# A change to a kernel

A Trainium2 kernel in raw Bass. Each change is traced through the code before it is run; then its result is given, and at the end why.

## The inputs

From the reference program:

~~~python
kernel_name = 'mk_recurrent_d2_jaxref_r8_34a7ce'
~~~

The reference program's inputs, by name, type and shape:

~~~text
L0_attn_x: float32 [4, 1024, 128]
L0_attn_k1: float32 [16, 128]
L0_attn_k2: float32 [16, 128]
L0_attn_k3: float32 [16, 128]
L0_attn_a1: float32 [16, 64, 1]
L0_attn_a2: float32 [16, 64, 1]
L0_attn_b1: float32 [16, 64, 1]
L0_attn_b2: float32 [16, 64, 1]
L0_attn_c: float32 [16, 64, 1]
L0_attn_value_weight: float32 [16, 128, 64]
L0_attn_output_weight: float32 [16, 128, 64]
L0_ffn_norm_w: float32 [128]
L0_ffn_w_macro: float32 [4, 128]
L0_ffn_w_micro: float32 [4, 2, 128]
L0_ffn_w1: float32 [8, 256, 128]
L0_ffn_w2: float32 [8, 128, 256]
L1_attn_rby: float32 [3]
L1_attn_Wq: float32 [128, 128]
L1_attn_bq: float32 [128]
L1_attn_Wk: float32 [128, 128]
L1_attn_bk: float32 [128]
L1_attn_Wv: float32 [128, 128]
L1_attn_bv: float32 [128]
L1_attn_Wo: float32 [128, 128]
L1_attn_bo: float32 [128]
L1_attn_ln_gamma: float32 [128]
L1_attn_ln_beta: float32 [128]
L1_ffn_wqkv: float32 [2, 128, 1536]
L1_ffn_q_scale: float32 [2, 64]
L1_ffn_k_scale: float32 [2, 64]
L1_ffn_wo: float32 [2, 512, 128]
L1_ffn_ln_g: float32 [2, 128]
L1_ffn_ln_b: float32 [2, 128]
L1_ffn_w1: float32 [2, 128, 682]
L1_ffn_b1: float32 [2, 682]
L1_ffn_w2: float32 [2, 341, 128]
L1_ffn_b2: float32 [2, 128]
~~~

## The kernel

This version passes the check below. Parts that the changes do not touch are left out, as marked.

~~~python
from contextlib import ExitStack
import numpy as np
import concourse.bass as bass
from concourse import mybir
from concourse.alu_op_type import AluOpType as ALU
ACT = mybir.ActivationFunctionType
F32 = mybir.dt.float32
BF16 = mybir.dt.bfloat16
I32 = mybir.dt.int32
AX = mybir.AxisListType.X
B, N, W = 4, 1024, 128
P = 128
T = N // P
HALF = 512
# ... lines 15 to 19 left out
NG, EPG = 4, 2
# ... lines 21 to 32 left out
MPH = 32
AHEAD = MPH + 6
CATCH_UP = 8
HL, DL, WIN = 8, 64, 64
# ... lines 37 to 42 stand in the diff
MAGIC = 1.5 * 2.0 ** 23
RSQRT_SEED = float(0x5F3759DF)
PM = 0.1 * float(np.sin(2.0 * np.pi * 0.25))
EPS_ADAPTIVE = 0.1 * float(np.sin(2.0 * np.pi * 0.5))
ENGINES = 4
def build(nc, d, out):
    with ExitStack() as ctx:
# ... lines 50 to 53 left out
        PS = ctx.enter_context(nc.psum_tensor("PS", [P, 8, HALF], F32))
        def pair(i):
            return PS[:, i:i + 2, :].rearrange("p a n -> p (a n)")
        res = {}
        for name, shape, dt in RESIDENT:
            res[name] = sb(name, [P] + list(shape), dt)
        ident, upper, ones = res["ident"], res["upper"], res["ones"]
        shift, shift_in = res["shift"], res["shift_in"]
# ... lines 62 to 69 left out
        sc = sb("sc", [P, 16])
# ... lines 71 to 73 left out
        x_in = sb("x_in", [P, T, W])
        xf = sb("xf", [P, T, W])
        s_at = sb("s_at", [P, T, W])
        zz = sb("zz", [P, T, W])
        x1 = sb("x1", [P, T, W])
        xn2 = sb("xn2", [P, T, W])
        tmp = sb("tmp", [P, T, W])
        tmp2 = sb("tmp2", [P, T, W])
        xa, s1 = s_at, zz
        xn = xn2
        xT = sb("xT", [P, N])
        st6 = sb("st6", [P, T, 6])
        mv = sb("mv", [P, T, 2])
        var = sb("var", [P, T])
        nr_y = sb("nr_y", [P, T])
        nr_t = sb("nr_t", [P, T])
# ... lines 90 to 92 left out
        def take(shape, dt=F32, at=None):
            n = int(np.prod(shape))
            words = n if dt == F32 else (n + 1) // 2
            if at is None:
                at = used[0]
                used[0] += words
            assert at + words <= 22272, (shape, at, words)
            v = arena[:, at:at + words]
            if dt == BF16:
                v = v.bitcast(BF16)
            names = " ".join(f"d{i}" for i in range(len(shape)))
            return v.rearrange(f"p ({names}) -> p {names}", **{f"d{i}": s for i, s in enumerate(shape)})
# ... lines 105 to 149 left out
        first = take([T, NG])
# ... lines 151 to 160 left out
        qkr = take([2, N], F32, at); at += 2 * N
# ... lines 162 to 171 left out
        vl = take([T, INNER])
        vz = take([T, INNER])
        ssq = take([T, 2 * HL])
        rq = take([T, 2 * HL])
        rqt = take([T, 2 * HL])
        ml = take([2, 2, 4])
        sl = take([3, 2, 4])
        rl = take([3, 2, 4])
        after = used[0]
        pl = take([3, 2, 4, KEYS])
        pt = take([2, 2, 4, P])
        olT = x_in[:].rearrange("p (q c) n -> p q c n", c=4)
        part = [take([2 * INNER], F32, after + i * 2 * INNER) for i in range(4)]
        hT = take([N], F32, after + 4 * 2 * INNER)
        flat = [v[:].rearrange("p t w -> p (t w)") for v in (tmp, x_in, s_at, tmp2)]
        qk_a = part[0:2] + flat[0:2]
# ... lines 188 to 200 stand in the diff
        S = {n: sem(n) for n in names}
        go, x_loaded, out_done, xn_tiles = sem("go"), sem("x_loaded"), sem("out_done"), sem("xn_tiles")
        S0 = {n: sem(n) for n in "w_loaded k_loaded one_set one_w dve0 act0 u_ready sn p_ps p_read2".split()}
        def stepper(eng, s):
            n = [0]
            def link(ins):
                n[0] += 1
                ins.then_inc(s, 1)
                eng.wait_ge(s, n[0])
# ... lines 210 to 230 left out
        ring_at = {v: i for i, v in enumerate(ring)}
        def ring_bank(kind, h, n):
            i = ring_at[kind, h, n]
            return i % 8 if i < MPH else 5 + i % 3
        ring_last, bank_user = [], {}
        for i, v in enumerate(ring):
            ring_last.append(bank_user.get(ring_bank(*v)))
# ... lines 238 to 243 stand in the diff
            eng.drain().then_inc(S["arrive"], 1)
            eng.wait_ge(go, b + 1)
        block = ctx.enter_context(nc.Block())
        @block.sync
        def _(sp):
            for name, _, _ in RESIDENT:
# ... lines 250 to 258 left out
            sp.dma_start(x_in[:], d["x"][0].rearrange("(t p) w -> p t w", p=P)).then_inc(x_loaded, 16)
            sp.sem_inc(S["out_gone"], 1)
            with sp.Fori(0, B) as b:
# ... lines 262 to 305 left out
                for l in range(DEPTH):
                    for t in range(T):
                        sp.wait_ge(S["vl"], l * T + t + 1)
                        if l == 0 and t == 0:
                            sp.wait_ge(S["cleared"], 3)
# ... lines 311 to 329 stand in the diff
                    if n not in l0_names:
                        sp.sem_clear(S[n])
                sp.sem_inc(go, 1)
                sp.wait_ge(out_done, b * 16 + 16)
                sp.sem_inc(S["out_gone"], 1)
            sp.wait_ge(x_loaded, 16 * (B + 1))
        @block.gpsimd
        def _(pool):
            with pool.Fori(0, B) as b:
# ... lines 339 to 351 left out
                for k in range(2 * LOOPS):
                    half = slice(T // 2 * (k % 2), T // 2 * (k % 2) + T // 2)
                    for e in range(E - 1):
# ... lines 355 to 358 left out
                        src = xn if k < 2 and e == 0 else zz
                        pool.tensor_tensor(zz[:, half], src[:, half], ym[:, m % 4], ALU.add).then_inc(S["z"], 1)
# ... lines 361 to 365 left out
                pool.memset(vz[64:P, 0], 0.0).then_inc(S["cleared"], 1)
                pool.wait_ge(S["cleared"], 3)
                for l in range(DEPTH):
                    for t in range(T + 2):
                        u = l * T + t
                        if t < T:
                            v = qk_a[u % 4]
                            pool.wait_ge(S["rotb"], u + 1)
                            pool.tensor_tensor(v, v, qk_b[u % 2], ALU.add).then_inc(S["rot"], 1)
                        if t >= 2:
                            k = u - 2
                            pool.wait_ge(S["rot"], k + 1)
                            pool.wait_ge(S["rqe"], k + 1)
                            v = qk_a[k % 4][:, INNER:].rearrange("p (h c) -> p h c", c=DL)
                            pool.tensor_tensor(v, v, bc(rq[:, t - 2, HL:], [P, HL, DL], 2), ALU.mult)\
                                .then_inc(S["qkr"], 1)
                    if l == 0:
                        pool.wait_ge(S["x2"], T)
                        pool.tensor_tensor(s1[:], s1[:], bc(gam[:], [P, T, W], 1), ALU.mult).then_inc(S["s1"], 1)
                        pool.wait_ge(S["s1"], 1)
                        pool.tensor_tensor(s1[:], s1[:], bc(res["ln_beta"][:], [P, T, W], 1), ALU.add)\
                            .then_inc(S["s1"], 1)
                    pool.wait_ge(S["xf"], (2 * l + 1) * T)
                    pool.wait_ge(S["hT"], 4 * l + 4)
                    pool.tensor_tensor(tmp2[:], xf[:], bc(res["b2f"][:, l], [P, T, W], 1), ALU.add)\
                        .then_inc(S["xb"], 1)
                meet(pool, b)
        @block.scalar
        def _(act):
# ... lines 395 to 410 left out
            with act.Fori(0, B) as b:
                link = stepper(act, S["act_step"])
                for i in range(2):
                    act.wait_ge(S["xnT_ps"], 4 * i + 4)
                    act.copy(xT[:, i * HALF:i * HALF + HALF], PS[:, 6 + i, :]).then_inc(S["xnT"], 1)
# ... lines 416 to 428 left out
                act.copy(cross3T[0:PCS * H0], PS[0:PCS * H0, 2:4, :].rearrange("p a n -> p (a n)")).then_inc(S["c3T"], 1)
                move_v(0)
                act.wait_ge(S["ab3T_ps"], 1)
                act.copy(AB3T, pair(4)).then_inc(S["ab3T"], 1)
                act.wait_ge(S["bx_ps"], 1)
                act.copy(bsb[:, 0], pair(6)).then_inc(S["bsb"], 1)
                move_v(1)
                move_v(2)
                for c in range(1, CH):
# ... lines 438 to 440 left out
                    act.copy(bsb[:, c % 2], pair(4)).then_inc(S["bsb"], 1)
# ... lines 442 to 445 left out
                for k in range(2 * LOOPS):
                    for e in range(E):
                        if k in (1, 2) and e == 3:
                            hf = (k + 1) % 2
# ... lines 450 to 452 left out
                        for c in ((0, 1, 2, 3) if e == 0 else (2 * e + 2, 2 * e + 3) if e + 1 < E else ()):
# ... lines 454 to 457 left out
                            act.activation(hs[:, n % 8], PS[:, up_bank("up", k, c), :], ACT.Silu).then_inc(S["hs"], 1)
# ... lines 459 to 467 left out
                        if k == 3 and e == 3:
                            act.wait_ge(S["z"], 3 * E)
                            act.activation(tmp[:, 0:T // 2], zz[:, 0:T // 2], ACT.Silu).then_inc(S["g0"], 1)
                act.wait_ge(S["z"], 4 * E)
                act.activation(tmp[:, T // 2:T], zz[:, T // 2:T], ACT.Silu).then_inc(S["g0"], 1)
                for i in range(2):
                    act.wait_ge(S["xaT_ps"], 4 * i + 4)
                    act.copy(xT[:, i * HALF:i * HALF + HALF], PS[:, i, :]).then_inc(S["xaT"], 1)
                for qk in range(2):
                    act.wait_ge(S["q_ps" if qk == 0 else "k_ps"], 1)
                    if qk == 0:
                        act.activation(qkf[:, 0], pair(2), ACT.Identity, bias=bqc, scale=cq).then_inc(S["qkf"], 1)
                    else:
                        act.activation(qkf[:, 1], pair(4), ACT.Identity, bias=res["bk"][:, 0:1]).then_inc(S["qkf"], 1)
                for qk in range(2):
                    act.wait_ge(S["qkf"], qk + 1)
                    act.copy(qk3[:, qk, 0], qkf[:, qk]).then_inc(S["bf1"], 1)
                for qk in range(2):
                    act.wait_ge(S["r1"], qk + 1)
                    act.copy(qk3[:, qk, 1], qkr[:, qk]).then_inc(S["bf2"], 1)
# ... lines 488 to 495 left out
                for n in range(2 * UNITS + 3):
# ... lines 497 to 501 left out
                    if n >= 16 and n % 16 == 2:
# ... lines 503 to 505 left out
                        if g and hq == 0:
                            act.wait_ge(S["on_moved"], 128 * g)
                        act.copy(on[:, HALF * hq:HALF * hq + HALF], PS[:, 4, :]).then_inc(S["on"], 1)
# ... lines 509 to 515 stand in the diff
                        u = l * T + t
                        if t >= 4:
                            k, tt = u - 4, t - 4
                            act.wait_ge(S["kq_ps"], 2 * k + 1)
                            act.copy(qT[:, :, P * tt:P * tt + P], PS[:, 6, :].rearrange("p (c n) -> p c n", c=4))\
                                .then_inc(S["kq"], 1)
                            act.wait_ge(S["kq_ps"], 2 * k + 2)
                            act.copy(kT[:, :, WIN + P * tt:WIN + P * tt + P],
                                     PS[:, 7, :].rearrange("p (c n) -> p c n", c=4)).then_inc(S["kq"], 1)
                        if t < T:
                            act.wait_ge(S["rotb"], u + 1)
                            if u >= 2:
                                act.wait_ge(S["ssq"], u - 1)
                            act.activation(qk_sq[u % 2], pair(2 * (t % 2)), ACT.Square).then_inc(S["sq"], 1)
                            act.copy(vl[:, t], PS[:, 4 + t % 2, :]).then_inc(S["vl"], 1)
                        if 2 <= t <= T and t % 2 == 0:
                            k = t - 2
                            act.wait_ge(S["ssq_ok"], u // 2)
                            act.activation(rqt[:, k:k + 2], ssq[:, k:k + 2], ACT.Sqrt).then_inc(S["rq0"], 1)
                    for u in range(T + 4):
                        n = T * l + u
                        if u < T:
                            act.wait_ge(S["ml"], n + 1)
                            if n >= 3:
                                act.wait_ge(S["pt_ps"], 2 * (n - 2))
                            for r in range(2):
                                for c in range(4):
                                    h = 2 * c + r
                                    act.activation(pl[:, n % 3, r, c], PS[:, 2 * (n % 2) + r, KEYS * c:KEYS * c + KEYS],
                                                   ACT.Exp, bias=ml[:, n % 2, r, c:c + 1], scale=rq[:, u, h:h + 1],
                                                   accum_out=sl[:, n % 3, r, c:c + 1]).then_inc(S["p_exp"], 1)
                        if 2 <= u <= T + 1:
                            m = n - 2
                            if m >= 2:
                                act.wait_ge(S["o_lps"], m - 1)
                            act.wait_ge(S["pt_ps"], 2 * m + 1)
                            act.copy(pt[:, m % 2, 0], PS[:, 4, :].rearrange("p (c n) -> p c n", c=4)).then_inc(S["pt"], 1)
                        if 3 <= u <= T + 2:
                            q = n - 3
                            act.wait_ge(S["o_lps"], q + 1)
                            if q >= 2:
# ... lines 557 to 576 stand in the diff
            dve.memset(one_f, 1.0).then_inc(S0["one_set"], 1)
            dve.memset(sc[:], 0.0).then_inc(S0["dve0"], 1)
            dve.wait_ge(S0["dve0"], 1)
            dve.wait_ge(S0["w_loaded"], 16 * len(RESIDENT))
# ... lines 581 to 583 left out
            def link(ins):
                k0[0] += 1
                ins.then_inc(S0["dve0"], 1)
                dve.wait_ge(S0["dve0"], k0[0])
# ... lines 588 to 642 left out
            def rsqrt(v, y, t_, steps=3):
                link(dve.tensor_scalar(t_.bitcast(I32), v.bitcast(I32), 1, None, ALU.logical_shift_right))
                link(dve.tensor_scalar(y.bitcast(I32), t_.bitcast(I32), -1.0, RSQRT_SEED, ALU.mult, ALU.add))
                for _ in range(steps):
# ... lines 647 to 664 stand in the diff
                                      ALU.mult, ALU.add).then_inc(done, 1)
            def layer_norm(src, dst, eps, done):
                norm_scales(src, eps)
                norm_apply(src, dst, S[done])
            dve.wait_ge(x_loaded, 16)
            norm_scales(x_in, 1e-5)
            norm_apply(x_in, xn, xn_tiles)
            with dve.Fori(0, B) as b:
                link = stepper(dve, S["dve_step"])
                def rms_scales(src, dst, ts):
                    a = slice(ts[0], ts[-1] + 1)
# ... lines 676 to 681 left out
                def rms_apply(src, dst, ts):
                    for t in ts:
                        dve.tensor_scalar(dst[:, t], src[:, t], nr_y[:, t:t + 1], None, ALU.mult).then_inc(S["xr"], 1)
# ... lines 685 to 711 left out
                    link(dve.tensor_tensor(c2, c2, bc(res["before"][:], sq4, 1), ALU.mult))
# ... lines 713 to 728 left out
                dve.wait_ge(xn_tiles, b * T + T)
# ... lines 730 to 788 left out
                def gate(hf):
                    half = slice(T // 2 * hf, T // 2 * hf + T // 2)
                    dve.wait_ge(S["g0"], hf + 1)
                    link(dve.tensor_tensor(tmp[:, half], tmp[:, half], s_at[:, half], ALU.mult))
                    link(dve.tensor_tensor(x1[:, half], x_in[:, half], tmp[:, half], ALU.add))
                    ts = range(T // 2 * hf, T // 2 * hf + T // 2)
                    norm_scales(x1, 1e-5, ts)
                    norm_apply(x1, xn2, S["xn2"], ts)
                for k in range(2 * LOOPS):
                    for e in range(E):
# ... lines 799 to 808 left out
                        if k in (1, 2):
                            nh = (k + 1) % 2
                            ts = range(T // 2 * nh, T // 2 * nh + T // 2)
# ... lines 812 to 826 left out
                dve.wait_ge(S["xn2"], T)
                dve.tensor_tensor(xa[:], xn2[:], pe_tok[:], ALU.add).then_inc(S["xa"], 1)
                for qk in range(2):
                    dve.wait_ge(S["bf1"], qk + 1)
                    dve.tensor_tensor(qkr[:, qk], qkf[:, qk], qk3[:, qk, 0], ALU.subtract).then_inc(S["r1"], 1)
# ... lines 832 to 838 left out
                for qk in range(2):
                    dve.wait_ge(S["bf2"], qk + 1)
                    dve.tensor_tensor(qk3[:, qk, 2], qkr[:, qk], qk3[:, qk, 1], ALU.subtract).then_inc(S["bf3"], 1)
# ... lines 842 to 850 left out
                for h in range(HALVES):
                    for n in range(MPH):
                        t, hf, j = n // 8, n // 2 % 2, n // 4 % 2 * 2 + n % 2
                        dve.wait_ge(S["mx_ps"], h * MPH + n + 1)
                        dve.tensor_reduce(mxp[:, h % 2, j, t, hf:hf + 1], PS[:, ring_bank("mx", h, n), :], AX, ALU.max)\
# ... lines 856 to 860 left out
                                           AX, ALU.max))
                    dve.tensor_scalar(mneg[:, h % 2], mneg[:, h % 2], -1.0, None, ALU.mult).then_inc(S["mneg"], 1)
                    if h == 0 or h == HALVES - 1:
# ... lines 864 to 877 stand in the diff
                dve.wait_ge(S["op_ps"], 1)
                dve.wait_ge(S["xab"], 1)
                link(dve.tensor_tensor(tmp.rearrange("p t w -> p (t w)"), pair(6), xa.rearrange("p t w -> p (t w)"),
                                       ALU.add))
                layer_norm(tmp, s1, epsr, "x2")
# ... lines 883 to 890 stand in the diff
                        if u >= 4:
                            dve.wait_ge(S["kq_ps"], 2 * u - 6)
                        if u >= 2:
                            dve.wait_ge(S["rot"], u - 1)
# ... lines 895 to 899 left out
                        for hf in range(2):
                            o = qk_b[u % 2].rearrange("p (q h f c) -> p q h f c", q=2, h=HL, f=2)[:, :, :, hf]
# ... lines 902 to 904 left out
                        ins.then_inc(S["rotb"], 1)
                    for t in range(T + 1):
# ... lines 907 to 909 left out
                        if t >= 1:
                            k = t - 1
                            dve.wait_ge(S["sq"], u)
                            dve.tensor_reduce(ssq[:, k], qk_sq[(u - 1) % 2].rearrange("p (h c) -> p h c", c=DL),
                                              AX, ALU.add).then_inc(S["ssq"], 1)
                        if 2 <= t and t % 2 == 0:
                            k = t - 2
                            y, v, w = rq[:, k:k + 2], ssq[:, k:k + 2], rqt[:, k:k + 2]
                            dve.wait_ge(S["ssq"], u)
                            dve.tensor_scalar(v, v, 1e-24, None, ALU.max).then_inc(S["ssq_ok"], 1)
                            dve.wait_ge(S["rq0"], u // 2)
                            link(dve.reciprocal(y, w))
                            link(dve.scalar_tensor_tensor(w, y, -0.5, y, ALU.mult, ALU.mult))
                            link(dve.tensor_tensor(w, w, v, ALU.mult))
                            dve.scalar_tensor_tensor(y, w, 1.5, y, ALU.add, ALU.mult).then_inc(S["rqe"], 2)
                    def own_half(t):
# ... lines 926 to 933 stand in the diff
                        return dve.bn_stats(st6[:, t], tmp[:, t])
                    for u in range(T + 6):
                        n = T * l + u
                        if 2 <= u <= T + 1:
                            m = n - 2
                            dve.wait_ge(S["p_exp"], 8 * (m + 1))
                            link(dve.reciprocal(rl[:, m % 3], sl[:, m % 3]))
                            v = pl[:, m % 3]
                            dve.tensor_tensor(v, v, bc(rl[:, m % 3], [P, 2, 4, KEYS], 3), ALU.mult).then_inc(S["pn"], 1)
                        if u < T:
                            sv = PS[:, 2 * (n % 2):2 * (n % 2) + 2, :].rearrange("p r (c k) -> p r c k", k=KEYS)
                            dve.wait_ge(S["s_lps"], n + 1)
                            if n >= 2:
                                dve.wait_ge(S["p_exp"], 8 * (n - 1))
                            link(dve.tensor_reduce(ml[:, n % 2], sv, AX, ALU.max))
                            dve.scalar_tensor_tensor(ml[:, n % 2], ml[:, n % 2], -1.0,
                                                     rq[:, u, 0:HL].rearrange("p (c r) -> p r c", r=2),
                                                     ALU.mult, ALU.mult).then_inc(S["ml"], 1)
                        if u >= 6:
                            t = u - 6
                            dve.wait_ge(S["ol_ps"], l * T + t + 1)
# ... lines 955 to 962 stand in the diff
                                dve.wait_ge(S["o_lps"], m - 1)
# ... lines 964 to 1000 stand in the diff
            def mm(o, w, v, start=True, stop=True, **kw):
                return pe.matmul(o, w, v, start=start, stop=stop, **kw)
            pe.wait_ge(S0["w_loaded"], 16 * len(RESIDENT))
            for i in range(2):
                for c in range(CH):
                    n = i * CH + c
                    pe.wait_ge(S0["sn"], n + 1)
                    for t in range(T):
                        ins = mm(PS[:, i, H0 * t:H0 * t + H0], sinb[:, n % 2, P * t:P * t + P], res["c_blk"][:, c],
# ... lines 1010 to 1020 stand in the diff
                transposes(xn, 6, None, "xnT_ps")
                pe.wait_ge(S["xnT"], 2)
                for t in range(T):
                    ins = mm(PS[:, 4, 48 * t:48 * t + 48], xT[:, P * t:P * t + P], res["k123"][:])
                ins.then_inc(S["lg"], 1)
                transposes(xr0, 6, "xr", "xrT_ps")
                def values(c):
                    if c:
                        pe.wait_ge(S["vsb"], c)
                    for hf in range(2):
                        ins = mm(PS[:, hf, :], res["vw"][:, P * c:P * c + P], xT[:, HALF * hf:HALF * hf + HALF])
                    ins.then_inc(S["v_ps"], 1)
                def spread(bank, at, v, c, done):
# ... lines 1034 to 1036 left out
                    ins.then_inc(S[done], 1)
# ... lines 1038 to 1045 left out
                mm(PS[:, 5, 0:T * H0], ones[:], rsum, start=False).then_inc(S["den_ps"], 1)
# ... lines 1047 to 1091 left out
                def up(k, c):
                    hf = k % 2
                    up_free(up_at["up", k, c])
                    src = xr0T if k < 2 else xT
                    mm(PS[:, up_bank("up", k, c), :], res["w1e"][:, P * c:P * c + P],
                       src[:, HALF * hf:HALF * hf + HALF]).then_inc(S["up_ps"], 1)
# ... lines 1098 to 1118 left out
                for k in range(2 * LOOPS):
                    if k >= 2:
                        pe.wait_ge(S["xrT"], k + 1)
                    for e in range(E):
                        if k in (1, 2) and e == 3:
                            up_free(up_at["xT", k + 1, 0])
                            hf = (k + 1) % 2
# ... lines 1126 to 1129 left out
                        if k in (1, 2) and e == 4:
                            up_free(up_at["rt", k + 1, 0])
                            hf = (k + 1) % 2
# ... lines 1133 to 1162 left out
                def maxima(lo, hi):
                    for m in range(lo, min(hi, MPH * HALVES), 2):
                        h, n = m // MPH, m % MPH
                        g, hq = h // 2, h % 2
                        t, hf, s = n // 8, n // 2 % 2, n // 4 % 2
# ... lines 1168 to 1186 left out
                for n in range(2 * UNITS + 3):
# ... lines 1188 to 1201 left out
                    if n >= 3:
# ... lines 1203 to 1208 left out
                        for j in range(GH):
                            c = HALF * (j % 2) + HALF // 2 * i
                            ins = mm(PS[32 * j:32 * j + 32, 4, HALF // 2 * i:HALF // 2 * i + HALF // 2],
                                     vaug[:, k, GH * (h // 2) + j], pb[:, (2 * u + j // 2) % 8, c:c + HALF // 2],
# ... lines 1213 to 1217 left out
                def out_products():
                    pe.wait_ge(S["otn"], 1)
                    for t in range(T):
                        ins = mm(PS[:, 6 + t // 4, W * (t % 4):W * (t % 4) + W], o_t[:, P * t:P * t + P], res["wo1"][:])
# ... lines 1222 to 1234 stand in the diff
                        u = l * T + t
                        if t >= 2:
                            pe.wait_ge(S["vl"], u - 1)
                        w = res["wqkv"][:, l]
                        for i, bank in enumerate((2 * (t % 2), 2 * (t % 2) + 1, 4 + t % 2)):
                            ins = mm(PS[:, bank, :], hT[:, P * t:P * t + P], w[:, HALF * i:HALF * i + HALF])
                        ins.then_inc(S["qkv_ps"], 1)
                    def kq(t):
                        u = l * T + t
                        for i in range(2):
                            pe.wait_ge(S["qkr" if i else "rot"], u + 1)
                            if u:
                                pe.wait_ge(S["kq"], 2 * u - 1 + i)
# ... lines 1248 to 1250 left out
                            ins.then_inc(S["kq_ps"], 1)
                    def scores(t):
                        n = T * l + t
                        if n >= 2:
                            pe.wait_ge(S["p_exp"], 8 * (n - 1))
                        for r in range(2):
                            for b2 in range(2):
                                first = 0 if t == 0 and b2 == 0 else 1
                                mm(PS[64 * b2:64 * b2 + 64, 2 * (n % 2) + r, :].rearrange("p (c k) -> p c k", k=KEYS),
                                   identb[64 * r:64 * r + 64, 64 * r:64 * r + 64],
                                   bc(band[64 * r:64 * r + 64, first], [64, 4, KEYS], 1), stop=False,
                                   tile_position=(64 * r, 64 * b2))
                        for c in range(4):
                            for b2 in range(2):
                                for r in range(2):
                                    rows = slice(64 * r, 64 * r + 64)
                                    w = P * t + WIN * b2
                                    ins = mm(PS[64 * b2:64 * b2 + 64, 2 * (n % 2) + r, KEYS * c:KEYS * c + KEYS],
                                             qT[rows, c, w:w + WIN], kT[rows, c, w:w + KEYS], start=False,
# ... lines 1270 to 1277 stand in the diff
                            pe.wait_ge(S["x2"], T)
                        if t >= 3:
                            kq(t - 3)
                    pe.wait_ge(S["kq"], 2 * T * (l + 1))
                    scores(0)
                    for u in range(T + 4):
# ... lines 1284 to 1286 left out
                        if 3 <= u <= T + 2:
                            m = n - 3
                            t = u - 3
                            pe.wait_ge(S["pt"], m + 1)
                            pe.wait_ge(S["ptd"], m + 1)
                            if t == 0:
                                pe.wait_ge(S["vz"], 16 * (2 * T - 1) * (l + 1))
                            if m:
                                pe.wait_ge(S["olT"], m)
# ... lines 1296 to 1302 left out
                            ins.then_inc(S["o_lps"], 1)
                        if 2 <= u <= T + 1:
                            m = n - 2
                            pe.wait_ge(S["pn"], m + 1)
                            for r in range(2):
                                if m:
                                    pe.wait_ge(S["ptd" if r else "pt"], m)
                                for c in range(4):
                                    ins = pe.transpose(PS[:, 4 + r, P * c:P * c + P], pl[:, m % 3, r, c], ident[:])
                                ins.then_inc(S["pt_ps"], 1)
                        if 4 <= u <= T + 3:
                            t = u - 4
                            q = l * T + t
                            pe.wait_ge(S["olT"], q + 1)
                            pe.wait_ge(S["xf"], 2 * T * l + t)
                            for c in range(4):
# ... lines 1319 to 1350 stand in the diff
    ("shift", (P,), F32), ("shift_in", (P,), F32), ("before", (NG, NG), F32),
    ("pos", (T,), F32), ("pe_base", (W // 2,), F32),
    ("k123", (48,), F32), ("vw", (HA,), F32), ("wo0", (CH, W), F32), ("pos_ab", (4, CH), F32), ("c_blk", (CH, H0), F32),
# ... lines 1354 to 1357 left out
    ("wqkv", (DEPTH, 3 * INNER), F32), ("qk_scale", (DEPTH, 2, 2, DL), F32), ("wol", (DEPTH, 4, W), F32),
    ("ln_g", (DEPTH,), F32), ("ln_b", (DEPTH,), F32), ("wf1", (DEPTH, 2 * HID), F32), ("wf2", (DEPTH, 3, W), F32),
    ("b1a", (DEPTH * 3,), F32), ("b1g", (DEPTH * 3,), F32), ("b2f", (DEPTH, W), F32),
]
def constants():
# ... lines 1363 to 1367 left out
    for base in (0, 64):
# ... lines 1369 to 1390 left out
    base = ((half + f(0.4 * DL)) / f(1.4 * DL)).astype(np.float64)
# ... lines 1392 to 1457 left out
~~~

## The check

Each version is built for the chip and then run in the instruction-level simulator with its race detector on. The run must end, and the outputs must be finite and agree with the reference within bounds. A version can fail by a data race, a semaphore race, a deadlock, NaN or inf, wrong values, a read of memory that it has not written, or a refusal by the build. The simulator fills memory that was never written with NaN and refuses most reads of bytes that still belong to an earlier tile.

## Change 1, to the kernel above

~~~diff
--- before.py
+++ after.py
@@ -37,6 +37,8 @@
 INNER = HL * DL
 HID = W * 4 * 2 // 3
 DEPTH = 2
+FU = 6
+LO, HI = range(T // 2), range(T // 2, T)
 HC = [(c, min(P, HID - c)) for c in range(0, HID, P)]
 KEYS = 2 * WIN
 TWO_PI = 2.0 * np.pi
@@ -188,13 +190,13 @@
         qk_b = flat[2:4]
         qk_sq = part[2:4]
         used[0] = 4 * (WIN + N)
-        gl = take([2, N])
+        gl = take([2, HALF])
         hg = take([3, N])
         names = """out_gone xnT_ps xnT lg clipped ex c3 c3T_ps c3T rs den_ps ab ab3 ab3T_ps ab3T v_ps vsb x_ps cv sm bx_ps bsb ax_ps t1 ub o s_ps s
         xr xrT_ps xrT rt rt_read rt_in rt_ex up_ps hs y ym z g0 xn2
         xa xaT_ps xaT q_ps k_ps v1_ps qkf bf1 r1 bf2 bf3 vaug scr_w qs_loaded0 qs_loaded1 qs_loaded2 qs_loaded3 mx_ps mx mneg mT_ps msp m_scr m_row
         st_ps p pv on on_moved otn xab op_ps x2 s1
-        sh_ps hsh hcp_v hT_ps hT hT_late qkv_ps sq rotb rqe qkr kq_ps kq vl s_lps ml p_exp pn ssq ssq_ok rq0 rot vz ptd pt_ps pt o_lps olT ol_ps xf
+        sh_ps hsh0 hsh1 hcp_v hT_ps hT hT_late qkv_ps sq rotb rqe qkr kq_ps kq vl s_lps ml p_exp pn ssq ssq_ok rq0 rot vz ptd pt_ps pt o_lps olT ol_ps xf
         ffn_tile g_ps a_ps gl hg y2_ps xb gfin obuf
         cleared dve_step act_step arrive""".split()
         l0_names = names[1:names.index("xn2")]
@@ -238,6 +240,8 @@
             bank_user[ring_bank(*v)] = v
         def stack_of(v, g, r):
             return v[GH * g:GH * g + GH].rearrange("(s r) i n -> r i s n", r=2)[r]
+        def hT_bank(l, i):
+            return (1, 2 if l == 0 else 6)[i]
         def bc(v, shape, axis):
             return v.unsqueeze(axis).broadcast_to(shape)
         def meet(eng, b):
@@ -311,19 +315,20 @@
                         sp.dma_start(vz[64:P, t], vl[0:64, t]).then_inc(S["vz"], 16)
                         if t < T - 1:
                             sp.dma_start(vz[0:64, t + 1], vl[64:P, t]).then_inc(S["vz"], 16)
-                    for t in range(T - 1):
-                        n = l * (T - 1) + t
+                    for t in range(T - 2):
+                        shifted = S["hsh%d" % (t % 2)]
+                        n = l * (T // 2 - 1) + t // 2
                         sp.wait_ge(S["xf"], 2 * T * l + t + 1)
                         if n:
-                            sp.wait_ge(S["hsh"], 32 * n)
-                        sp.dma_start(tmp[1:P, t, 64:W], xf[0:P - 1, t, 64:W]).then_inc(S["hsh"], 16)
+                            sp.wait_ge(shifted, 32 * n)
+                        sp.dma_start(tmp[1:P, t, 64:W], xf[0:P - 1, t, 64:W]).then_inc(shifted, 16)
                         if t == 0:
-                            sp.dma_start(tmp[0:1, t, 64:W], d["zero"]).then_inc(S["hsh"], 16)
+                            sp.dma_start(tmp[0:1, t, 64:W], d["zero"]).then_inc(shifted, 16)
                         else:
-                            sp.dma_start(tmp[0:1, t, 64:W], xf[P - 1:P, t - 1, 64:W]).then_inc(S["hsh"], 16)
+                            sp.dma_start(tmp[0:1, t, 64:W], xf[P - 1:P, t - 1, 64:W]).then_inc(shifted, 16)
                 sp.wait_ge(S["xf"], (2 * DEPTH - 1) * T)
                 sp.dma_start(x_in[:], x_next).then_inc(x_loaded, 16)
-                sp.wait_ge(S["obuf"], 1)
+                sp.wait_ge(S["obuf"], 2)
                 sp.dma_start(ob_, tmp2[:]).then_inc(out_done, 16)
                 sp.wait_ge(S["arrive"], ENGINES)
                 for n in names:
@@ -509,7 +514,7 @@
                 for l in range(DEPTH):
                     for i in range(2):
                         act.wait_ge(S["hT_ps"], 16 * l + 4 * i + 4)
-                        act.copy(hT[0:64, i * HALF:i * HALF + HALF], PS[0:64, 1 + i, :]).then_inc(S["hT"], 1)
+                        act.copy(hT[0:64, i * HALF:i * HALF + HALF], PS[0:64, hT_bank(l, i), :]).then_inc(S["hT"], 1)
                     if l == 0:
                         act.wait_ge(S["cleared"], 3)
                     for t in range(T + 4):
@@ -557,20 +562,26 @@
                                 act.wait_ge(S["ol_ps"], q - 1)
                             act.copy(olT[:, q % 2], PS[:, 6, :].rearrange("p (c n) -> p c n", c=4))\
                                 .then_inc(S["olT"], 1)
-                    for i in range(2):
+                    def normed(i):
                         act.wait_ge(S["hT_ps"], 16 * l + 8 + 4 * i + 4)
                         act.activation(xT[:, i * HALF:i * HALF + HALF], PS[:, 1 + i, :], ACT.Identity,
                                        bias=res["ln_b"][:, l:l + 1], scale=res["ln_g"][:, l:l + 1])\
                             .then_inc(S["hT"], 1)
-                    for i, (c, m) in enumerate(HC):
-                        n = l * 3 + i
+                    act.activation(sc[0:1, 8:9], ident[0:1, 0:1], ACT.Gelu)
+                    normed(0)
+                    for v in range(FU):
+                        n = FU * l + v
+                        c, m = HC[v % 3]
                         act.wait_ge(S["g_ps"], n + 1)
                         if n >= 2:
                             act.wait_ge(S["hg"], n - 1)
-                        act.activation(gl[0:m, n % 2], PS[0:m, 3:5, :].rearrange("p a n -> p (a n)"), ACT.Gelu,
-                                       bias=res["b1g"][0:m, l * 3 + i:l * 3 + i + 1]).then_inc(S["gl"], 1)
-                act.wait_ge(S["xf"], 2 * T * DEPTH)
-                act.activation(tmp[:], xf[:], ACT.Silu).then_inc(S["gfin"], 1)
+                        act.activation(gl[0:m, n % 2], PS[0:m, 3 + n % 2, :], ACT.Gelu,
+                                       bias=res["b1g"][0:m, l * 3 + v % 3:l * 3 + v % 3 + 1]).then_inc(S["gl"], 1)
+                        if v == 1:
+                            normed(1)
+                for i in range(2):
+                    act.wait_ge(S["xf"], 2 * T * DEPTH - (T // 2 if i == 0 else 0))
+                    act.activation(tmp[:, 4 * i:4 * i + 4], xf[:, 4 * i:4 * i + 4], ACT.Silu).then_inc(S["gfin"], 1)
                 meet(act, b)
         @block.vector
         def _(dve):
@@ -647,18 +658,32 @@
                     link(dve.scalar_tensor_tensor(t_, y, -0.5, y, ALU.mult, ALU.mult))
                     link(dve.tensor_tensor(t_, t_, v, ALU.mult))
                     link(dve.scalar_tensor_tensor(y, t_, 1.5, y, ALU.add, ALU.mult))
-            def norm_scales(src, eps, ts=range(T)):
+            def moments(eps, ts):
                 a = slice(ts[0], ts[-1] + 1)
-                if src is not None:
-                    for t in ts:
-                        ins = dve.bn_stats(st6[:, t], src[:, t])
-                    link(ins)
                 for t in ts:
                     ins = dve.bn_aggr(mv[:, t], st6[:, t])
                 link(ins)
                 link(dve.tensor_scalar(var[:, a], mv[:, a, 1], eps, None, ALU.add))
-                rsqrt(var[:, a], nr_y[:, a], nr_t[:, a])
+                y, t_ = nr_y[:, a], nr_t[:, a]
+                link(dve.tensor_scalar(t_.bitcast(I32), var[:, a].bitcast(I32), 1, None, ALU.logical_shift_right))
+                link(dve.tensor_scalar(y.bitcast(I32), t_.bitcast(I32), -1.0, RSQRT_SEED, ALU.mult, ALU.add))
+            def newton(ts):
+                a = slice(ts[0], ts[-1] + 1)
+                v, y, t_ = var[:, a], nr_y[:, a], nr_t[:, a]
+                link(dve.scalar_tensor_tensor(t_, y, -0.5, y, ALU.mult, ALU.mult))
+                link(dve.tensor_tensor(t_, t_, v, ALU.mult))
+                link(dve.scalar_tensor_tensor(y, t_, 1.5, y, ALU.add, ALU.mult))
+            def offsets(ts):
+                a = slice(ts[0], ts[-1] + 1)
                 link(dve.scalar_tensor_tensor(nmr[:, a], mv[:, a, 0], -1.0, nr_y[:, a], ALU.mult, ALU.mult))
+            def norm_scales(src, eps, ts=range(T)):
+                for t in ts:
+                    ins = dve.bn_stats(st6[:, t], src[:, t])
+                link(ins)
+                moments(eps, ts)
+                for _ in range(3):
+                    newton(ts)
+                offsets(ts)
             def norm_apply(src, dst, done, ts=range(T)):
                 for t in ts:
                     dve.tensor_scalar(dst[:, t], src[:, t], nr_y[:, t:t + 1], nmr[:, t:t + 1],
@@ -864,14 +889,15 @@
                         max_rows(h)
                 dve.wait_ge(S["msp"], HALVES)
                 dve.wait_ge(S["on"], HALVES)
-                def shifted_half(l):
-                    dve.memset(hT[64:P, 0:1], 0.0).then_inc(S["hT_late"], 1)
-                    for i in range(2):
-                        dve.wait_ge(S["hT_ps"], 16 * l + 4 * i + 4)
-                        n = HALF - i
-                        dve.tensor_copy(hT[64:P, HALF * i + 1:HALF * i + 1 + n], PS[64:P, 1 + i, 0:n])\
-                            .then_inc(S["hT_late"], 1)
-                shifted_half(0)
+                def shifted_half(l, i):
+                    if i == 0:
+                        dve.memset(hT[64:P, 0:1], 0.0).then_inc(S["hT_late"], 1)
+                    dve.wait_ge(S["hT_ps"], 16 * l + 4 * i + 4)
+                    n = HALF - i
+                    dve.tensor_copy(hT[64:P, HALF * i + 1:HALF * i + 1 + n], PS[64:P, hT_bank(l, i), 0:n])\
+                        .then_inc(S["hT_late"], 1)
+                shifted_half(0, 0)
+                shifted_half(0, 1)
                 dve.wait_ge(S["on_moved"], 128 * NGRP)
                 link(dve.reciprocal(den_t, den_t))
                 dve.scalar_tensor_tensor(o_t, o_t, ofac, den_t, ALU.mult, ALU.mult).then_inc(S["otn"], 1)
@@ -883,8 +909,6 @@
                 dve.wait_ge(S["x2"], T)
                 for l in range(DEPTH):
                     xs = xn2 if l == 0 else xf
-                    if l:
-                        shifted_half(l)
                     def rotate(t):
                         u = l * T + t
                         dve.wait_ge(S["qkv_ps"], u + 1)
@@ -926,8 +950,8 @@
                         dve.wait_ge(S["xf"], 2 * T * l + t + 1)
                         dve.tensor_copy(tmp[:, t, 0:64], xf[:, t, 0:64]).then_inc(S["hcp_v"], 1)
                     def late_stats(t):
-                        if t < T - 1:
-                            dve.wait_ge(S["hsh"], 32 * (l * (T - 1) + t + 1))
+                        if t < T - 2:
+                            dve.wait_ge(S["hsh%d" % (t % 2)], 32 * (l * (T // 2 - 1) + t // 2 + 1))
                             dve.wait_ge(S["hcp_v"], (T + 1) * l + t + 1)
                         else:
                             dve.wait_ge(S["hcp_v"], (T + 1) * (l + 1))
@@ -955,8 +979,18 @@
                             dve.tensor_tensor(xf[:, t], xs[:, t], PS[:, 7, 0:W], ALU.add).then_inc(S["xf"], 1)
                             if t:
                                 own_half(t - 1)
-                            if t >= 2:
-                                late_stats(t - 2)
+                            if 2 <= t <= 4:
+                                link(late_stats(t - 2))
+                            if t == 4:
+                                link(late_stats(3))
+                                moments(1e-5, LO)
+                            if t == 5:
+                                newton(LO)
+                                newton(LO)
+                                offsets(LO)
+                            if t == 6:
+                                norm_apply(tmp, s_at, S["ffn_tile"], LO)
+                                late_stats(4)
                         if 3 <= u <= T + 2:
                             m = n - 3
                             if m >= 2:
@@ -964,37 +998,70 @@
                             dve.wait_ge(S["pt_ps"], 2 * m + 2)
                             dve.tensor_copy(pt[:, m % 2, 1], PS[:, 5, :].rearrange("p (c n) -> p c n", c=4))\
                                 .then_inc(S["ptd"], 1)
+                            if u == T + 2:
+                                newton(LO)
                     own_half(T - 1)
-                    late_stats(T - 2)
+                    late_stats(5)
                     dve.wait_ge(S["sh_ps"], l + 1)
-                    dve.tensor_copy(tmp[:, T - 1, 64:W], PS[:, 7, W:W + 64]).then_inc(S["hcp_v"], 1)
-                    link(late_stats(T - 1))
-                    norm_scales(None, 1e-5)
-                    norm_apply(tmp, s_at, S["ffn_tile"])
-                    if l == DEPTH - 1:
-                        dve.wait_ge(x_loaded, b * 16 + 32)
-                        dve.wait_ge(S["ffn_tile"], T * DEPTH)
-                        norm_scales(x_in, 1e-5)
-                    for i, (c, m) in enumerate(HC):
-                        n = l * 3 + i
+                    dve.tensor_copy(tmp[:, T - 2:T, 64:W], PS[:, 0, 0:W].rearrange("p (t c) -> p t c", t=2))\
+                        .then_inc(S["hcp_v"], 1)
+                    late_stats(6)
+                    link(late_stats(7))
+                    moments(1e-5, HI)
+                    for _ in range(3):
+                        newton(HI)
+                    offsets(HI)
+                    def gated(v):
+                        n = FU * l + v
+                        i, hf = v % 3, v // 3
+                        m = HC[i][1]
                         dve.wait_ge(S["gl"], n + 1)
                         dve.wait_ge(S["a_ps"], n + 1)
-                        dve.scalar_tensor_tensor(hg[0:m, i], PS[0:m, 5:7, :].rearrange("p a n -> p (a n)"),
-                                                 res["b1a"][0:m, n:n + 1], gl[0:m, n % 2], ALU.add, ALU.mult)\
+                        dve.scalar_tensor_tensor(hg[0:m, i, HALF * hf:HALF * hf + HALF], PS[0:m, 5 + n % 2, :],
+                                                 res["b1a"][0:m, l * 3 + i:l * 3 + i + 1], gl[0:m, n % 2], ALU.add, ALU.mult)\
                             .then_inc(S["hg"], 1)
-                        if l == DEPTH - 1 and i == 1:
-                            norm_apply(x_in, xn, xn_tiles)
-                    dve.wait_ge(S["xb"], l + 1)
-                    for i in range(2):
+                    def last_add(i):
                         dve.wait_ge(S["y2_ps"], 2 * l + i + 1)
                         v = tmp2[:, 4 * i:4 * i + 4].rearrange("p t w -> p (t w)")
                         o = xf[:, 4 * i:4 * i + 4].rearrange("p t w -> p (t w)")
-                        dve.tensor_tensor(o, v, PS[:, 7 if i == 0 else 0, :], ALU.add).then_inc(S["xf"], T // 2)
-                    dve.wait_ge(S["xf"], 2 * T * (l + 1))
-                dve.wait_ge(S["gfin"], 1)
+                        dve.tensor_tensor(o, v, PS[:, 7 * i, :], ALU.add).then_inc(S["xf"], T // 2)
+                    end = l == DEPTH - 1
+                    gated(0)
+                    norm_apply(tmp, s_at, S["ffn_tile"], HI)
+                    gated(1)
+                    gated(2)
+                    if end:
+                        dve.wait_ge(x_loaded, b * 16 + 32)
+                        dve.wait_ge(S["ffn_tile"], T * DEPTH)
+                        for t in range(T):
+                            ins = dve.bn_stats(st6[:, t], x_in[:, t])
+                        link(ins)
+                        moments(1e-5, range(T))
+                    gated(3)
+                    dve.wait_ge(S["xb"], l + 1)
+                    last_add(0)
+                    if end:
+                        newton(range(T))
+                    gated(4)
+                    if end:
+                        newton(range(T))
+                    gated(5)
+                    if end:
+                        newton(range(T))
+                        offsets(range(T))
+                    else:
+                        shifted_half(l + 1, 0)
+                    last_add(1)
+                    if end:
+                        norm_apply(x_in, xn, xn_tiles)
+                    else:
+                        shifted_half(l + 1, 1)
                 dve.wait_ge(S["s1"], 2)
-                link(dve.tensor_tensor(tmp[:], tmp[:], s1[:], ALU.mult))
-                dve.tensor_tensor(tmp2[:], tmp[:], x1[:], ALU.add).then_inc(S["obuf"], 1)
+                for i in range(2):
+                    dve.wait_ge(S["gfin"], i + 1)
+                    link(dve.tensor_tensor(tmp[:, 4 * i:4 * i + 4], tmp[:, 4 * i:4 * i + 4], s1[:, 4 * i:4 * i + 4], ALU.mult))
+                    dve.tensor_tensor(tmp2[:, 4 * i:4 * i + 4], tmp[:, 4 * i:4 * i + 4], x1[:, 4 * i:4 * i + 4], ALU.add)\
+                        .then_inc(S["obuf"], 1)
                 meet(dve, b)
         @block.tensor
         def _(pe):
@@ -1010,11 +1077,11 @@
                                  start=(c == 0 and t == 0), stop=(c == CH - 1), skip_group_check=True)
                     ins.then_inc(S0["p_ps"], 1)
             pe.wait_ge(S0["p_read2"], 1)
-            def transposes(src, bank, ready, done, base=0):
-                for t in range(T):
+            def transposes(src, bank, ready, done, base=0, ts=range(T)):
+                for t in ts:
                     if ready:
                         pe.wait_ge(S[ready], base + t + 1)
-                    pe.transpose(PS[:, bank + t // 4, P * (t % 4):P * (t % 4) + P], src[:, t], ident[:])\
+                    pe.transpose(PS[:, bank + (t - ts[0]) // 4, P * (t % 4):P * (t % 4) + P], src[:, t], ident[:])\
                         .then_inc(S[done], 1)
             with pe.Fori(0, B) as b:
                 pe.wait_ge(xn_tiles, b * T + T)
@@ -1222,13 +1289,9 @@
                     ins.then_inc(S["op_ps"], 1)
                 for l in range(DEPTH):
                     xs = xn2 if l == 0 else xf
-                    if l:
-                        pe.wait_ge(S["xf"], 2 * T * l)
-                    else:
+                    if l == 0:
                         pe.wait_ge(S["xn2"], T)
-                    transposes(xs, 1, None, "hT_ps")
-                    pe.wait_ge(S["hT"], 4 * l + 2)
-                    pe.wait_ge(S["hT_late"], 3 * l + 3)
+                        transposes(xn2, 1, None, "hT_ps")
                     if l == 0:
                         pe.wait_ge(S["on"], HALVES)
                     def qkv(t):
@@ -1270,8 +1333,17 @@
                                              stop=(c == 3), tile_position=(64 * r, 64 * b2))
                         ins.then_inc(S["s_lps"], 1)
                     for t in range(T + 3):
+                        if t == 0:
+                            pe.wait_ge(S["hT"], 4 * l + (1 if l else 2))
+                            pe.wait_ge(S["hT_late"], 3 * l + (2 if l else 3))
+                        if t == 3:
+                            pe.wait_ge(S["hT"], 4 * l + 2)
+                            pe.wait_ge(S["hT_late"], 3 * l + 3)
                         if t < T:
                             qkv(t)
+                        if l and t == 0:
+                            pe.wait_ge(S["xf"], 2 * T * l)
+                            transposes(xf, 6, None, "hT_ps", ts=HI)
                         if l == 0 and t == 1:
                             out_products()
                         if t == 2 and l == 0:
@@ -1319,32 +1391,51 @@
                                 ins = mm(PS[:, 7, 0:W], olT[:, q % 2, c], res["wol"][:, l, c],
                                          start=(c == 0), stop=(c == 3))
                             ins.then_inc(S["ol_ps"], 1)
+                    def last_shift(t, o):
+                        mm(PS[:, 0, o:o + 64], shift[:], xf[:, t, 64:W], stop=False)
+                        return mm(PS[:, 0, o:o + 64], shift_in[:], xf[:, t - 1, 64:W], start=False)
+                    pe.wait_ge(S["xf"], (2 * l + 1) * T - 1)
+                    last_shift(T - 2, 0)
+                    transposes(s_at, 1, "ffn_tile", "hT_ps", T * l, LO)
                     pe.wait_ge(S["xf"], (2 * l + 1) * T)
-                    mm(PS[:, 7, W:W + 64], shift[:], xf[:, T - 1, 64:W], stop=False)
-                    mm(PS[:, 7, W:W + 64], shift_in[:], xf[:, T - 2, 64:W], start=False).then_inc(S["sh_ps"], 1)
-                    transposes(s_at, 1, "ffn_tile", "hT_ps", base=T * l)
-                    pe.wait_ge(S["hT"], 4 * l + 4)
-                    def second(k):
-                        pe.wait_ge(S["hg"], 3 * l + k + 1)
-                        c, m = HC[k]
-                        for t in range(T):
-                            ins = mm(PS[:, 7 if t < 4 else 0, W * (t % 4):W * (t % 4) + W], hg[0:m, k, P * t:P * t + P],
+                    last_shift(T - 1, 64).then_inc(S["sh_ps"], 1)
+                    def first(v):
+                        n = FU * l + v
+                        hf = v // 3
+                        c, m = HC[v % 3]
+                        for part, bank, done, read in ((HID, 3, "g_ps", "gl"), (0, 5, "a_ps", "hg")):
+                            if n >= 2:
+                                pe.wait_ge(S[read], n - 1)
+                            mm(PS[0:m, bank + n % 2, :], res["wf1"][:, l, part + c:part + c + m],
+                               xT[:, HALF * hf:HALF * hf + HALF]).then_inc(S[done], 1)
+                    def second(v):
+                        k, hf = v % 3, v // 3
+                        pe.wait_ge(S["hg"], FU * l + v + 1)
+                        m = HC[k][1]
+                        for t in (HI if hf else LO):
+                            ins = mm(PS[:, 7 * hf, W * (t % 4):W * (t % 4) + W], hg[0:m, k, P * t:P * t + P],
                                      res["wf2"][0:m, l, k], start=(k == 0 and t % 4 == 0), stop=(k == 2),
                                      skip_group_check=True)
-                            if k == 2 and t % 4 == 3:
-                                ins.then_inc(S["y2_ps"], 1)
-                    for i, (c, m) in enumerate(HC):
-                        n = l * 3 + i
-                        for part, bank, done, read in ((HID, 3, "g_ps", "gl"), (0, 5, "a_ps", "hg")):
-                            if n:
-                                pe.wait_ge(S[read], n)
-                            for k in range(2):
-                                ins = mm(PS[0:m, bank + k, :], res["wf1"][:, l, part + c:part + c + m],
-                                         xT[:, HALF * k:HALF * k + HALF])
-                            ins.then_inc(S[done], 1)
-                        if i:
-                            second(i - 1)
+                        if k == 2:
+                            ins.then_inc(S["y2_ps"], 1)
+                    pe.wait_ge(S["hT"], 4 * l + 3)
+                    first(0)
+                    first(1)
+                    second(0)
+                    transposes(s_at, 2, "ffn_tile", "hT_ps", T * l, HI)
+                    first(2)
+                    second(1)
+                    pe.wait_ge(S["hT"], 4 * l + 4)
+                    first(3)
                     second(2)
+                    first(4)
+                    second(3)
+                    first(5)
+                    second(4)
+                    if l < DEPTH - 1:
+                        pe.wait_ge(S["xf"], (2 * l + 1) * T + T // 2)
+                        transposes(xf, 1, None, "hT_ps", ts=LO)
+                    second(5)
                 meet(pe, b)
 RESIDENT = [
     ("ident", (P,), F32), ("upper", (P,), F32), ("pick", (H0,), F32), ("ones", (P,), F32),
~~~

### Trace

1. Hunks, in the diff's order.
- Constants FU=6, LO=0..3, HI=4..7.
- `gl` shrinks to [2,512]; `hsh` becomes `hsh0`/`hsh1`.
- `hT_bank` gives banks 1,2 for layer 0 and 1,6 for layer 1.
- SP shifts tiles 0..5 only and waits for `obuf` 2.
- ACT: hT copies use the new banks, a dummy Gelu writes `sc[0:1,8:9]`, `normed(0/1)`, six half-width Gelus, final Silu in halves.
- DVE: `norm_scales` is split into `moments`, `newton`, `offsets`; `shifted_half(l,i)`; the LO norm moves inside attention; six `gated`; a split end.
- PE: `transposes` takes `ts`; layer-1 hT transposes move; shifts of tiles 6,7 go to bank 0; `first`/`second` work by halves.

2. Arena. `used[0] = 4*(WIN+N)` = 4352; gl takes 1024 words to 5376, hg 3072 to 8448. Before, the end was 9472, so the span only shrinks. `gl[0:m, n % 2]` is [m,512] and matches `PS[0:m, 3 + n % 2, :]`. The owners of 4352..8448 are in omitted lines; every word was already in the old gl/hg span.
`pl` and `pt` start at `after`: 3072+2048 words. hT lies at after+4096, which is `pt[1]`. Layer 1's hT is now filled before layer 0's FFN ends, but the last PE read of `pt[1]` precedes its FFN matmuls, and the writers wait for `hT_ps` 20, raised later on PE. Safe.

3. hsh counts. For t=0..5, n = 3l + t//2: layer 0 gives 0,0,1,1,2,2; layer 1 gives 3,3,4,4,5,5. Each shift adds 32 to its parity's semaphore, and SP waits 32n before the next pair. `late_stats(4)`, layer 0, waits hsh0 96; `late_stats(5)`, layer 1, waits hsh1 192. Both are exact totals, so no other pair can satisfy them. Both names stand in `names`, so they are created and cleared.

4. Is the LO normalisation complete? DVE at u=8,9,10 has t=2,3,4 and links stats 0,1,2. At u=10 it also links stats 3: `own_half(3)` has just raised `hcp_v` to 4, and SP's shift 3 needs only xf 4. Then `moments`. The same trip ends with `if u == T + 2: newton(LO)`. At u=11, two more Newton steps and `offsets`; at u=12, `norm_apply(tmp, s_at, ..., LO)`. Three steps before use, as in the old `rsqrt`.
Does writing s_at at u=12 hit `qk_b[0]`? Its Pool readers raised `rot`, PE's kq transposes waited on that, and DVE's `ol_ps` wait follows them. Ordered.

5. Tiles 6 and 7. `last_shift(6, 0)` waits xf 8(2l+1)-1: seven tiles in layer 0, and it reads xf[6], xf[5]. Bank 0 was last read by ACT exp of score tile 6; DVE's `pn` waits for `p_exp`, and PE waited for `pn`. The second shift's start clears bank 0's written bits, but columns 0..63 are finished and, by the Trainium skill on PSUM, only bits are cleared, not data. `sh_ps` rises after both; DVE copies PSUM [P,2,64] to SBUF, a legal operand pair. `hcp_v` gets 8+1=9 per layer, matching `(T + 1) * (l + 1)`.
PE needs `ffn_tile` 4 before the second shift; DVE gives it at u=12, ahead of its `sh_ps` wait. No cycle.

6. FFN loop, layer 0. PE: first(0) banks 3,5; first(1) banks 4,6; second(0) waits hg 1. ACT's normed(0) waits `hT_ps` 12 and raises hT to 3, which first(0) needs. DVE gated(0) gives hg 1, then applies HI; PE transposes HI into bank 2 (`hT_ps` 16). ACT, after v=0 and v=1, runs normed(1), giving hT 4. PE does first(2) (gl 1, hg 1) and second(1) (hg 2), then waits for hT 4. Runs through.
Middle: first(3), n=3, waits gl 2 and hg 2, so banks 4 and 6 are read out. ACT's `gl[1]` at n=3 waits hg 2. Last: first(5) waits gl 4 and hg 4. Layer 1 begins with n=6, waiting gl 5 and hg 5, with attention's own readbacks between.
second(0) starts bank 0; DVE had read the shifts out and waited `hcp_v` before gated(0). second(3) starts bank 7 at t=4, where `t % 4 == 0`; tile 7's residual read was covered by the xf wait. y2_ps rises at second(2) and second(5).

7. Layer seam. DVE: gated(3), last_add(0) (y2_ps 1, xf 12), gated(4), gated(5), shifted_half(1,0), last_add(1), shifted_half(1,1). PE: second(4), wait xf 12, transpose LO to bank 1 (`hT_ps` 20), second(5), then layer 1. shifted_half(1,0) waits 20, already issued without help from it. last_add(1) needs second(5), which needs only hg 6.
PE t=0 waits hT 5 and `hT_late` 5: ACT's first copy makes 4+1, DVE's memset and copy make 3+2. qkv(0) writes banks 0,1,4: bank 0 was read before xf 12, bank 1 is covered by those two waits, bank 4 by gl 6 through hg 6. PE then waits xf 16 and transposes HI into bank 6, freed by gated(5). `hT_ps` reaches 24, and ACT and DVE copy.
qkv(0..2) read hT columns below 384 while the late copies write 512 up. At t=3 PE waits hT 6 and `hT_late` 6, ahead of qkv(3) and of kq(0) in bank 6. ACT and DVE share banks 1 and 6 on partitions 0..63 and 64..127, different quadrants, which the Trainium skill reports as clean.

8. Is xf overwritten too early? last_add waits xb (Pool's read), and DVE earlier waited all hsh and `sh_ps`. The dropped wait on xf 16 at the layer's end: DVE's next read of xf follows `hT_ps` 24, raised after PE's own wait for 16. Covered.

9. Last layer. SP loads x_in after xf 24, when PE's olT reads are done. DVE waits x_loaded and ffn_tile 16 before overwriting st6 and nr_y; three Newton steps and offsets precede `norm_apply(x_in, xn, xn_tiles)`, 8 increments. Silu halves wait xf 28 and 32, the totals after last_add(0) and last_add(1). Final products wait gfin 1, 2; SP waits obuf 2.

10. New names. `link` is late bound, so the preamble and the loop use their own steppers. `def first` in the PE function hides the arena tile `first`; no printed PE line uses that tile, and `scores` has its own local. `sc[0:1,8:9]`: other uses of that column are in omitted lines; both operands were initialised before the loop. A vital value there would be damaged, which cannot be settled here.

11. Weighing. No count, bank or order failed. The riskiest new access is qkv(0) of layer 1 on bank 1 and half-filled hT; it is closed by `pe.wait_ge(S["hT_late"], 3 * l + (2 if l else 3))` with its hT partner, and later by the waits at t == 3. What remains is the unseen use of column 8 and of `first`. The forecast is a pass.

Verdict before the run: it passes the check (chance of passing: 86 in 100).

### Result

The version passed the check. It also gave the right result on a Trainium2 chip.

## Why change 1 passed

A near version failed with a data race:

~~~text
PsumBankConflict: PSUM bank conflict (core 0): PE WRITE(PS) and the earlier Activation READ(PS) both use PSUM bank 2, partitions 0-31, and nothing orders them: the earlier instruction is Activation instruction #267 and engine PE is only synchronized with Activation instructions through #266.
Prior Instruction I-1460 : ACT TensorCopy wait:S[hT_ps]>=8 out=[dt.float32@arena_set+21696:[[22272, 64], [1, 512]]] in=[dt.float32@PS_set+1024:[[4096, 64], [1, 512]]]  update:S[hT]++1
[cut]
~~~

From that version to this one:

~~~diff
--- before.py
+++ after.py
@@ -1004,5 +1004,5 @@
                     late_stats(5)
                     dve.wait_ge(S["sh_ps"], l + 1)
-                    dve.tensor_copy(tmp[:, T - 2:T, 64:W], PS[:, 7, W:2 * W].rearrange("p (t c) -> p t c", t=2))\
+                    dve.tensor_copy(tmp[:, T - 2:T, 64:W], PS[:, 0, 0:W].rearrange("p (t c) -> p t c", t=2))\
                         .then_inc(S["hcp_v"], 1)
                     late_stats(6)
@@ -1335,6 +1335,6 @@
                     for t in range(T + 3):
                         if t == 0:
-                            pe.wait_ge(S["hT"], 4 * l + 1)
-                            pe.wait_ge(S["hT_late"], 3 * l + 2)
+                            pe.wait_ge(S["hT"], 4 * l + (1 if l else 2))
+                            pe.wait_ge(S["hT_late"], 3 * l + (2 if l else 3))
                         if t == 3:
                             pe.wait_ge(S["hT"], 4 * l + 2)
@@ -1393,11 +1393,11 @@
                             ins.then_inc(S["ol_ps"], 1)
                     def last_shift(t, o):
-                        mm(PS[:, 7, o:o + 64], shift[:], xf[:, t, 64:W], stop=False)
-                        return mm(PS[:, 7, o:o + 64], shift_in[:], xf[:, t - 1, 64:W], start=False)
+                        mm(PS[:, 0, o:o + 64], shift[:], xf[:, t, 64:W], stop=False)
+                        return mm(PS[:, 0, o:o + 64], shift_in[:], xf[:, t - 1, 64:W], start=False)
                     pe.wait_ge(S["xf"], (2 * l + 1) * T - 1)
-                    last_shift(T - 2, W)
+                    last_shift(T - 2, 0)
                     transposes(s_at, 1, "ffn_tile", "hT_ps", T * l, LO)
                     pe.wait_ge(S["xf"], (2 * l + 1) * T)
-                    last_shift(T - 1, W + 64).then_inc(S["sh_ps"], 1)
+                    last_shift(T - 1, 64).then_inc(S["sh_ps"], 1)
                     def first(v):
                         n = FU * l + v
~~~

The place most easily broken is layer 0's `qkv(1)`. There `hT_bank(0, 1)` is bank 2, and `qkv(1)` writes `(2 * (t % 2), 2 * (t % 2) + 1, 4 + t % 2)`, that is banks 2, 3 and 5. The second-half copies, ACT on partitions 0..63 and DVE on 64..127, must have read bank 2 by then. The wait at `t == 0` ensures it: for `l == 0` it asks `hT` 2 and `hT_late` 3, which both second copies must raise.

The near version asked `4 * l + 1` and `3 * l + 2`, so `hT` 1 and `hT_late` 2, in layer 0. Its message fits: the ACT copy waiting `S[hT_ps]>=8` is the second one, and PE was synchronised only through #266. The PE instruction is not named; it is likely the first matmul of `qkv(1)`. The message does not report the same gap for DVE's copy. The diff's other lines move the last shifts from bank 7, which DVE's add of tile 7 may still be reading when `xf` is only `(2 * l + 1) * T - 1`, to bank 0; the message concerns bank 2 and does not report on that.

Layer 1 may ask 5 and 5, because `hT_bank(1, 1)` is bank 6. No qkv writes that bank, and the waits at `t == 3` come before `kq(0)`.

The deciding rule is that two engines must be ordered on one PSUM bank and 32-partition quadrant. It comes from the Trainium skill's PSUM page, and the message applies it. The passing version also gave the right result on the chip.

The trace in hindsight. Step 7 decided it, but only for layer 1: it showed bank 1 covered by `hT` 5 and `hT_late` 5, and bank 6 by the waits at `t == 3`. Step 11 quotes the conditional line, yet no step runs its layer 0 arm (2 and 3), which keeps bank 2 from `qkv(1)`.

Step 4 is false in "SP's shift 3 needs only xf 4": there n = 0 + 3 // 2 = 1, so `sp.wait_ge(shifted, 32 * n)` also needs `hsh1` 32, from shift 1. That adds no cycle. Step 2 is false in "the writers wait for `hT_ps` 20": `shifted_half(1, 0)` issues `dve.memset(hT[64:P, 0:1], 0.0)` before that wait. The memset is still safe, because `last_add(0)` has already waited for `y2_ps` 1, which PE raises after its last read of `pt[1]`.

Steps 2 and 10 rested on left-out lines, the other owners of the arena words and of `sc` column 8. The result shows no harm from either on the inputs run.

To carry over. When a wait is loosened so that matmuls start on half-filled data, and the bank map differs by layer, check for each layer which PSUM banks the first matmuls overwrite and whether the semaphore value covers the last copy out of each bank.
